# A change to a kernel

A Trainium2 kernel in raw Bass. Each change is traced through the code before it is run; then its result is given, and at the end why.

## The inputs

From the reference program:

~~~python
kernel_name = 'mk_vit_tower_d2_tok_img1024_r4_39a4b9'
~~~

The reference program's inputs, by name, type and shape:

~~~text
x: float32 [32, 3, 96, 96]
L0_tok_W: float32 [256, 768]
L0_tok_b: float32 [256]
L0_attn_wq: float32 [256, 256]
L0_attn_wk: float32 [256, 256]
L0_attn_wv: float32 [256, 256]
L0_attn_wo: float32 [256, 256]
L0_ffn_w1: float32 [1024, 256]
L0_ffn_conv_w: float32 [1024, 1, 3]
L0_ffn_conv_b: float32 [1024]
L0_ffn_w2: float32 [256, 1024]
L1_attn_a_params: float32 [128]
L1_attn_B_w: float32 [256, 256]
L1_attn_C_w: float32 [256, 256]
L1_attn_D: float32 [256]
L1_ffn_W_exp: float32 [256, 1024]
L1_ffn_b_exp: float32 [1024]
L1_ffn_up_weights: float32 [10, 512, 2, 2]
L1_ffn_up_bias: float32 [1024]
L1_ffn_down_weights: float32 [10, 512, 2, 2]
L1_ffn_W_con: float32 [1024, 256]
L1_ffn_b_con: float32 [256]
L1_ffn_down_bias: float32 [256]
~~~

## The kernel

This version passes the check below. Parts that the changes do not touch are left out, as marked.

~~~python
from contextlib import ExitStack
import numpy as np
import concourse.bass as bass
from concourse import mybir
F32 = mybir.dt.float32
BF16 = mybir.dt.bfloat16
I32 = mybir.dt.int32
ALU = mybir.AluOpType
ACT = mybir.ActivationFunctionType
AX_X = mybir.AxisListType.X
P = 128
IMGS, SIDE, PATCH, CH = 32, 96, 16, 3
T = (SIDE // PATCH) ** 2
NTOK = IMGS * T
NT = NTOK // P
D = 256
DC = D // P
IN = PATCH * PATCH * CH
INC = IN // P
H, DK = 16, 16
HID = 1024
HC = HID // P
G = 4
GT = NTOK // G
GI = IMGS // G
QUADS = IMGS // 4
Q0 = T - 32
NEG = -1.0e30
ROUND = 1.5 * 2.0**23
EPS = 1e-5
LOGB = 7
TILES_OF_GROUP = [-(-GT * (g + 1) // P) for g in range(G)]
LN_GROUPS = [(0 if g == 0 else TILES_OF_GROUP[g - 1], TILES_OF_GROUP[g]) for g in range(G)]
HALF_TILES = [TILES_OF_GROUP[1], NT]
DOWN_BLOCKS = {2 * HC - 4: (0, 1), 2 * HC - 3.5: (2,), 2 * HC - 3: (3,), 2 * HC - 2.5: (4,), 2 * HC - 2: (5,), 2 * HC - 1.5: (6, 7)}
UP_TURNS = {0: 4, 6: 2, 7: 3}
UP_PARTS = [(0, NTOK // 2 // P * P), (NTOK // 2 // P * P, NTOK)]
UP_GROUPS = [(0, 4), (4, 6), (6, NT)]
STATE_TILES = [(GT * g // P, GT * (g + 1) // P) for g in range(G)]
DVE_TAPS = (1, 3, 5, 7)
POOL_TILES = [1, 3, 5, 7]
SCALE_BATCHES = [(0, NTOK // 2 // P), (NTOK // 2 // P, 6), (6, NT)]
TILES_AFTER = {3: LN_GROUPS[2], 6: LN_GROUPS[3]}
TRIPLES = [(c, 3 * k, min(3, 8 - 3 * k)) for c in range(2) for k in range(3)]
BIG = [t for t in TRIPLES if t[2] == 3]
SMALL = [t for t in TRIPLES if t[2] == 2]
STEP_QUADS = [*range(QUADS // 2), None, *range(QUADS // 2, QUADS)]
STEPS = len(STEP_QUADS)
QKV_ORDER = [(0, 1, 2)] * (G - 1) + [(0, 2, 1)]
FIRST = STEP_QUADS.index(None)
def pool_taps_before(n):
    return sum(k not in DVE_TAPS for k in range(n))
def pair_blocks(stage):
    s = 1 << (stage - LOGB)
    return [(p // s * 2 * s + p % s, p // s * 2 * s + p % s + s) for p in range(4)]
def vit_tower(nc, d, out):
    with ExitStack() as ctx:
        def sb(name, shape, dt=F32):
            return ctx.enter_context(nc.sbuf_tensor(name, shape, dt))
        def sem(name):
            return ctx.enter_context(nc.semaphore(name))
        wide = ctx.enter_context(nc.psum_tensor("wide", [P, 4, 512], F32))
        rows_pair = ctx.enter_context(nc.psum_tensor("rows", [P, 2, 512], F32))
        rows = [rows_pair[:, i, :] for i in range(2)]
        turn = [ctx.enter_context(nc.psum_tensor(f"turn{i}", [P, 512], F32)) for i in range(2)]
        h = sb("h", [P, NT, D])
        u = sb("u", [P, NT, D])
        xT = sb("xT", [P, DC, NTOK])
        xTb = xT[:, 0, :].bitcast(BF16).rearrange("p (c t) -> p c t", c=DC)
        def projection_bank(j):
            return rows[j % 2][:, 0:D]
        def frequency_banks(g):
            return wide[:, 2 * (g % 2):2 * (g % 2) + 2, 0:GT]
        def up_banks(n):
            if n < HC:
                return [wide[:, n % 2, 0:UP_PARTS[0][1]]]
            size = (UP_PARTS[1][1] - UP_PARTS[1][0]) // 2
            return [wide[:, 2 * ((n + 1) % 2) + q, 0:size] for q in range(2)]
        def state_bank(j):
            return rows[(j + 1) % 2][:, 0:D]
        def tok_bank(j):
            return (*rows, *turn)[j % 4][:, 0:D]
        region_x = sb("region_x", [P, NT * INC * P])
        region_h = sb("region_h", [P, HC * NTOK])
# ... lines 85 to 87 left out
        def view(region, start, *shape):
            n = int(np.prod(shape))
            v = region[:, start:start + n]
            if len(shape) == 1:
                return v
            names = "abcd"[:len(shape)]
            return v.rearrange(f"p ({' '.join(names)}) -> p {' '.join(names)}",
                               **{k: s for k, s in zip(names[1:], shape[1:])})
        x_in = view(region_x, 0, NT, INC, P)
        k2 = view(region_x, 0, DC, 2, NTOK)
        hq = region_x[:, 0:HC * NTOK // 2].bitcast(BF16).rearrange("p (m t) -> p m t", m=HC)
        down_tab = view(region_x, 0, 2032)
        con_a = view(region_x, 2032, HC, D)
# ... lines 101 to 137 left out
        w2q = sb("w2q", [P, HC, D], BF16)
        fb = sb("fb", [P, DC, D])
        cf = sb("cf", [P, DC, D])
        w_up = sb("w_up", [P, DC, HID])
        consts = sb("consts", [P, d["consts"].shape[1]])
        vecs = sb("vecs", [P, d["vecs"].shape[1]])
        sines = sb("sines", [P, P])
        bias_tok = sb("bias_tok", [P, D])
        d_row = sb("d_row", [P, D])
        con_bias = sb("con_bias", [P, 2, D])
        ones = sb("ones", [P, P])
        scan_mask = sb("scan_mask", [P, 2 * GT])
        vbd = [sb(f"vbd{i}", [P, DC, 4, 8 * (DK + 1)]) for i in range(2)]
        vbd4 = sb("vbd4", [P, DC, 4, 8 * (DK + 1)])
        vm4 = sb("vm4", [P, DC, 4, P])
        sm4 = sb("sm4", [P, H, 32])
        inv_rows = sb("inv_rows", [P, NTOK])
        identb = sb("identb", [P, P], BF16)
        powers = sb("powers", [P, 2, T])
        powers_d = sb("powers_d", [P, 3, T])
        stat = sb("stat", [P, 2, 6])
        mv = sb("mv", [P, NT, 2])
        rs = sb("rs", [P, 4, NT])
        half_neg = sb("half_neg", [P, NT])
        neg_round = sb("neg_round", [P, 1])
        warm = sb("warm", [P, 1])
        diagonal = sb("diagonal", [P, DC, P])
        rstd = sb("rstd", [P, NT])
        shift = sb("shift", [P, NT])
        q_sc = sb("q_sc", [P, 6, NT])
        mx = sb("mx", [P, H])
        rec = sb("rec", [P, H])
        tiny = sb("tiny", [P, 64])
        cw = sb("cw", [P, HC, 3])
        up_bias = sb("up_bias", [P, HC])
        w1_raw = w_up[:, :, :].rearrange("p c n -> p (c n)")
        w2_raw = view(region_e, 2048, 2048)
        w_qkv_flat = w_qkv[:, :, :, :].rearrange("p a k n -> p (a k n)")
        q_tmp = [view(region_w, 0, HC, P), view(w_qkv_flat, 0, HC, P)]
        spec = [region_r[:, 6 * 2 * GT:6 * 2 * GT + NTOK], view(region_w, HC * P, NTOK)]
        up_t = [inv_rows[:, 0:1024], sm4[:, :, :].rearrange("p h k -> p (h k)")]
        at = [0]
        def part(n):
            at[0] += n
            return consts[:, at[0] - n:at[0]]
        ident = part(P)
        cos_t, sin_t = part(T), part(T)
        k_mask, v_mask, v4_mask = part(2), part(3), part(4)
        causal, causal4 = part(T), part(32)
        ind3, ind4 = part(8), part(8)
        conv_w = vecs[:, 0:24].rearrange("p (m k) -> p m k", k=3)
        conv_b = vecs[:, 24:32]
        up_b = vecs[:, 32:40]
        x_up = vecs[:, 40:88].rearrange("p (s q r c) -> p s q r c", s=3, q=4, r=2)
        x_down = vecs[:, 88:136].rearrange("p (s q r c) -> p s q r c", s=3, q=4, r=2)
        names = """ld_wtok0 ld_wtok1 ld_wtok2 ld_consts ld_vecs ld_bias ld_qkv ld_w1 ld_w2 ld_ssm ld_wo ld_rows ld_up
            ld_down ld_con st_out
            dve act pool
            tok_ps tok_h ln_mv up_mv ln_rstd qk_swapped rope hb_ok ln_x lnq_x ln_ps ln_t qkv_ps qk_raw qk_cos rope_q rope_k v_mask
            sc_ps sc_sm sm_max sm_sub sm_exp vt_ps vt_sb pt_ps pt_sb o_ps o_on ot_ps ot_sb
            q4_ok vbd_ones
            wo_ps wo_h xq_ok xq_ps xq_t f1_ps f1_a f1_y0 f1_y1 f1_y f1_h2 mx_ok mx_ps mx_sc ms_ps ms_sb q_mul
            q2_ok f2_ps f2_h fb_ps fwd_g scan_ok bwd_a bwd_b spec_ok cf_ps cf_h
            up_ps up_g dn_ps dn_o
            w_sum w_tot w_clip w_ok cw_ok ssm_ps ssm_sb lam_ps lam_sb pow_ok bf_even bf_t bf_ps bf_z bf_across bf_mul bf_add bf_zz bf_tr bf_w
            dbf_u dbf_c dbf_ps dbf_w ones_ok mask_ok idb_ok diag_ok""".split()
        names += [f"ld_x{j}" for j in range(NT)]
        S = {n: sem(n) for n in names}
        count = {n: 0 for n in names}
        def inc(ins, name):
            count[name] += 1
            ins.then_inc(S[name], 1)
            return count[name]
        block = ctx.enter_context(nc.Block())
        def dve_program(dve):
            tt, ts, stt = dve.tensor_tensor, dve.tensor_scalar, dve.scalar_tensor_tensor
            def step(ins):
                dve.wait_ge(S["dve"], inc(ins, "dve"))
            def stats(j, name="ln_mv"):
                step(dve.bn_stats(stat[:, j % 2, :], h[:, j, :]))
                inc(dve.bn_aggr(mv[:, j, :], stat[:, j % 2, :]), name)
            def magnitudes(n):
                dve.wait_ge(S[("ld_w1", "ld_w2")[n]], 16)
                inc(dve.tensor_reduce(tiny[:, 2 + n:3 + n], (w1_raw, w2_raw)[n], AX_X, ALU.add, apply_absolute_value=True), "w_sum")
            def weight_scales():
                dve.wait_ge(S["w_tot"], 1)
                step(ts(tiny[:, 4:6], wide[:, 3, 0:2], 1.0 / (HID * D), 1e-5, ALU.mult, ALU.max))
                step(dve.reciprocal(tiny[:, 6:8], tiny[:, 4:6]))
                dve.wait_ge(S["ld_vecs"], 16)
                inc(ts(cw[:, :, :], conv_w, tiny[:, 4:5], None, ALU.mult), "cw_ok")
            def clip(n):
                w = (w1_raw, w2_raw)[n]
                step(ts(w, w, tiny[:, 6 + n:7 + n], 1.0, ALU.mult, ALU.min))
                inc(ts(w, w, -1.0, ROUND, ALU.max, ALU.add), "w_clip")
            def eigenvalues():
                om, om2, den, neg2 = (tiny[:, 8 + i:9 + i] for i in range(4))
# ... lines 234 to 246 left out
            def double_powers(m):
                pr_, pi_ = powers[:, 0, :], powers[:, 1, :]
                n = min(m, T - 1 - m)
                a, b = slice(1, n + 1), slice(m + 1, m + n + 1)
                cm, dm = pr_[:, m:m + 1], pi_[:, m:m + 1]
                ts(tiny[:, 16:16 + n], pi_[:, a], dm, None, ALU.mult)
                step(ts(tiny[:, 32:32 + n], pr_[:, a], dm, None, ALU.mult))
                stt(pr_[:, b], pr_[:, a], cm, tiny[:, 16:16 + n], ALU.mult, ALU.subtract)
                step(stt(pi_[:, b], pi_[:, a], cm, tiny[:, 32:32 + n], ALU.mult, ALU.add))
                if m + n == T - 1:
                    dve.tensor_copy(powers_d[:, 0, :], pi_)
                    inc(ts(powers_d[:, 1, :], pi_, -1.0, None, ALU.mult), "pow_ok")
# ... lines 259 to 270 left out
            def softmax(n):
                dst, mask, keys = (sm4[:, :, :], causal4, 32) if n == FIRST else (sm[n % 2], causal, T)
                dve.wait_ge(S["sc_ps"], n + 1)
                if n >= 2:
                    dve.wait_ge(S["sm_exp"], n - 1)
                for c in range(DC):
                    src = wide[:, :, c * 2 * keys:(c + 1) * 2 * keys].rearrange("p r (j k) -> p r j k", j=2)
                    k = inc(tt(dst[:, 8 * c:8 * c + 8, :].rearrange("p (r j) k -> p r j k", j=2), src,
                               mask.unsqueeze(1).unsqueeze(1).broadcast_to([P, 4, 2, keys]), ALU.add), "sc_sm")
                dve.wait_ge(S["sc_sm"], k)
                step(dve.tensor_reduce(mx[:, :], dst, AX_X, ALU.max))
                inc(tt(dst, dst, mx[:, :].unsqueeze(2).broadcast_to([P, H, keys]), ALU.subtract), "sm_sub")
            def paths(bufs, table, ups):
                cur = table[:, 0:16]
                at_f = 16
                for s in range(1, LOGB):
# ... lines 287 to 299 left out
                    at_f += 2 * n
                return ins
            def across(stage, dst, src, weight):
                blocks = pair_blocks(stage)
                for q, (a, b) in enumerate(blocks):
                    for r, o in enumerate((a, b)):
                        ins = ts(dst[:, o, :], src[:, b, :], weight(q, r, 1), None, ALU.mult)
                step(ins)
                for q, (a, b) in enumerate(blocks):
                    for r, o in enumerate((a, b)):
                        ins = stt(dst[:, o, :], src[:, a, :], weight(q, r, 0), dst[:, o, :], ALU.mult, ALU.add)
                return ins
            def across_up(lo, hi):
                for n in range(lo, hi):
                    q, r = divmod(n, 2)
                    a, b = pair_blocks(LOGB + 2)[q]
                    dve.wait_ge(S["bf_mul"], n + 1)
                    o = (a, b)[r]
                    ins = inc(stt(up_z[:, o, :], up_e[:, a, :], x_up[:, 2, q, r, 0:1], up_z[:, o, :], ALU.mult, ALU.add), "bf_add")
                if hi == HC:
                    dve.wait_ge(S["bf_add"], ins)
                    inc(tt(up_bias[:, :], up_z[:, :, D], up_b, ALU.add), "bf_zz")
            def images(ap):
                return ap.rearrange("p c (i t) -> p (c i) t", t=T)
            for g in range(G):
                cols = slice(g * GT, (g + 1) * GT)
# ... lines 326 to 351 left out
            def divide(n):
                o = rows[1][:, 0:H * 17].rearrange("p (h e) -> p h e", e=17)
                dve.wait_ge(S["o_ps"], n + 1)
                if n >= 2:
                    dve.wait_ge(S["ot_ps"], n - 1)
                step(dve.reciprocal(rec[:, :], o[:, :, 16]))
                inc(tt(on[n % 2], o[:, :, 0:DK], rec[:, :].unsqueeze(2).broadcast_to([P, H, DK]), ALU.mult), "o_on")
# ... lines 359 to 368 left out
            def quantise(g):
                lo, hi = LN_GROUPS[g]
                dve.wait_ge(S["lnq_x"], hi)
                step(dve.tensor_reduce(q_sc[:, 0, lo:hi], u[:, lo:hi, :], AX_X, ALU.max, apply_absolute_value=True))
                step(ts(q_sc[:, 3, lo:hi], q_sc[:, 0, lo:hi], 1e-5, 1.0 / 127.0, ALU.max, ALU.mult))
                step(dve.reciprocal(q_sc[:, 2, lo:hi], q_sc[:, 3, lo:hi]))
                for j in range(lo, hi):
                    ins = ts(u[:, j, :], u[:, j, :], q_sc[:, 2, j:j + 1], ROUND, ALU.mult, ALU.add)
                step(ins)
                for j in range(lo, hi):
                    inc(ts(xq[:, j, :], u[:, j, :], ROUND + 127.0, ROUND, ALU.min, ALU.subtract), "xq_ok")
            for j in range(NT):
                dve.wait_ge(S["wo_ps"], j + 1)
# ... lines 382 to 388 left out
            def dequantise(n):
                half = n // HC
                dve.wait_ge(S["f1_ps"], n + 1)
                if n >= 3:
                    dve.wait_ge(S["f1_y"], n - 2)
                if n % HC == 0:
                    dve.wait_ge(S["xq_t"], HALF_TILES[half])
                if n == 0:
                    dve.wait_ge(S["bf_tr"], HC)
                inc(tt(conv_a[n % 3].rearrange("p (q t) -> p q t", q=2), wide[:, 2 * (n % 2):2 * (n % 2) + 2, 0:GT],
                       inv_rows[:, 2 * GT * half:2 * GT * (half + 1)].rearrange("p (q t) -> p q t", q=2), ALU.mult), "f1_a")
            def convolve(n):
                m = n % HC
                a = conv_a[n % 3].rearrange("p (i t) -> p i t", t=T)
                y = conv_y[n % 3].rearrange("p (i t) -> p i t", t=T)
                if n in DVE_TAPS:
                    dve.wait_ge(S["f1_y0"], n + 1)
                    step(stt(y[:, :, 1:T], a[:, :, 0:T - 1], cw[:, m, 0:1], y[:, :, 1:T], ALU.mult, ALU.add))
                else:
                    dve.wait_ge(S["f1_y1"], pool_taps_before(n) + 1)
                inc(stt(y[:, :, 0:T - 1], a[:, :, 1:T], cw[:, m, 2:3], y[:, :, 0:T - 1], ALU.mult, ALU.add), "f1_y")
            def largest(batch, piece=0, pieces=1):
                lo, hi = (0, NTOK // 2) if batch == 0 else (max(NTOK // 2, SCALE_BATCHES[batch][0] * P), SCALE_BATCHES[batch][1] * P)
                lo, hi = lo + (hi - lo) * piece // pieces, lo + (hi - lo) * (piece + 1) // pieces
                dve.wait_ge(S["f1_h2"], HC if batch == 0 else 2 * HC)
                ins = dve.tensor_reduce(inv_rows[:, lo:hi], h2[:, :, lo:hi].rearrange("p m t -> p t m"), AX_X, ALU.max,
                                         apply_absolute_value=True)
                if piece == pieces - 1:
                    inc(ins, "mx_ok")
            def token_scales(batch):
                lo, hi = SCALE_BATCHES[batch]
                dve.wait_ge(S["mx_ps"], batch + 1)
                n = hi - lo
                step(dve.tensor_reduce(q_sc[:, 0, lo:hi], turn[0][:, 0:n * P].rearrange("p (j t) -> p j t", j=n), AX_X, ALU.max))
                step(ts(q_sc[:, 5, lo:hi], q_sc[:, 0, lo:hi], 1e-5, 1.0 / 127.0, ALU.max, ALU.mult))
                inc(dve.reciprocal(q_sc[:, 4, lo:hi], q_sc[:, 5, lo:hi]), "mx_sc")
                step(ts(q_sc[:, 1, lo:hi], q_sc[:, 5, lo:hi], tiny[:, 5:6], None, ALU.mult))
            def quantise_hidden(j):
                tile = slice(j * P, j * P + P)
                if j in POOL_TILES:
                    dve.wait_ge(S["q_mul"], POOL_TILES.index(j) + 1)
                else:
                    dve.wait_ge(S["ms_sb"], 1 + [lo <= j < hi for lo, hi in SCALE_BATCHES].index(True))
                    if j >= 2:
                        dve.wait_ge(S["q2_ok"], j - 1)
                    step(tt(q_tmp[j % 2], h2[:, :, tile], inv_rows[:, tile].unsqueeze(1).broadcast_to([P, HC, P]), ALU.mult))
                inc(ts(hq[:, :, tile], q_tmp[j % 2], ROUND, ROUND, ALU.add, ALU.subtract), "q2_ok")
            def add_projection(j):
                dve.wait_ge(S["f2_ps"], j + 1)
                n = inc(stt(h[:, j, :], projection_bank(j), q_sc[:, 1, j:j + 1], h[:, j, :], ALU.mult, ALU.add), "f2_h")
                dve.wait_ge(S["f2_h"], n)
                stats(j)
            dequantise(0)
            dequantise(1)
            for n in range(2 * HC):
                if n + 2 < 2 * HC:
                    dequantise(n + 2)
                convolve(n)
                if n == 1:
                    quantise(3)
                if HC <= n < HC + 3:
                    largest(0, n - HC, 3)
                if n == HC + 4:
                    token_scales(0)
            def powered(ap, table):
                return ap.unsqueeze(1).broadcast_to([P, table, T])
            def ph(ap):
                return ap.rearrange("p (i t) -> p i t", t=T)
            def rotate_back(g):
                t0, t1, t2 = ssm_t[3 * (g % 2):3 * (g % 2) + 3]
                b = frequency_banks(g)
                dve.wait_ge(S["fb_ps"], g + 1)
                if g == 0:
                    dve.wait_ge(S["f1_h2"], 2 * HC)
                if g >= 2:
                    dve.wait_ge(S["spec_ok"], g - 1)
                tt(t0.rearrange("p c (i t) -> p c i t", t=T), b.rearrange("p c (i t) -> p c i t", t=T),
                   powers[:, 0, :].unsqueeze(1).unsqueeze(1).broadcast_to([P, 2, GI, T]), ALU.mult)
                tt(ph(t1[:, 0]), ph(b[:, 1]), powered(powers_d[:, 0, :], GI), ALU.mult)
                n = inc(tt(ph(t1[:, 1]), ph(b[:, 0]), powered(powers_d[:, 1, :], GI), ALU.mult), "fwd_g")
                dve.wait_ge(S["fwd_g"], n)
                step(tt(t0, t0, t1, ALU.add))
                if g >= 2:
                    dve.wait_ge(S["bwd_b"], g - 1)
                n = inc(dve.tensor_tensor_scan(t2.rearrange("p c t -> p (c t)"), scan_mask[:, :],
                                               t0.rearrange("p c t -> p (c t)"), 0.0, ALU.mult, ALU.add), "scan_ok")
                dve.wait_ge(S["scan_ok"], n)
                inc(tt(t0.rearrange("p c (i t) -> p c i t", t=T), t2.rearrange("p c (i t) -> p c i t", t=T),
                       powers[:, 0, :].unsqueeze(1).unsqueeze(1).broadcast_to([P, 2, GI, T]), ALU.mult), "bwd_a")
            def rotate_forth(g):
                t0, t1, t2 = ssm_t[3 * (g % 2):3 * (g % 2) + 3]
                dve.wait_ge(S["bwd_a"], g + 1)
                dve.wait_ge(S["bwd_b"], g + 1)
                for c in range(2):
                    ins = tt(spec[c][:, g * GT:(g + 1) * GT], t0[:, c], t1[:, c], ALU.add)
                inc(ins, "spec_ok")
            def add_states(lo, hi):
                for j in range(lo, hi):
                    dve.wait_ge(S["cf_ps"], j + 1)
                    n = inc(tt(h[:, j, :], state_bank(j), h[:, j, :], ALU.add), "cf_h")
                    dve.wait_ge(S["cf_h"], n)
                    stats(j, "up_mv")
            largest(1)
            quantise_hidden(0)
            quantise_hidden(1)
            token_scales(1)
            quantise_hidden(2)
            add_projection(0)
            largest(2)
            quantise_hidden(3)
            add_projection(1)
            token_scales(2)
            quantise_hidden(4)
            add_projection(2)
            add_projection(3)
            quantise_hidden(5)
            add_projection(4)
            quantise_hidden(6)
            add_projection(5)
            quantise_hidden(7)
            rotate_back(0)
            add_projection(6)
            quantise_hidden(8)
            add_projection(7)
            rotate_forth(0)
            add_projection(8)
            rotate_back(1)
            rotate_forth(1)
            add_states(0, 4)
            rotate_back(2)
            rotate_back(3)
            rotate_forth(2)
            rotate_forth(3)
            add_states(4, NT)
            dve.wait_ge(S["ld_down"], 16 * LOGB)
            dve.wait_ge(S["bf_tr"], HC)
            inc(paths(down_u, down_tab, False), "dbf_u")
            dve.wait_ge(S["ld_con"], 16)
            for n, (dst, src) in enumerate(((con_b, con_a), (con_a, con_b), (con_b, con_a))):
                ins = across(LOGB + 2 - n, dst, src, lambda q, r, c: x_down[:, 2 - n, q, c, r:r + 1])
                if n < 2:
                    step(ins)
                else:
                    inc(ins, "dbf_c")
            for j in range(NT):
                dve.wait_ge(S["dn_ps"], j + 1)
                dve.wait_ge(S["hb_ok"], j + 1)
                inc(tt(u[:, j, :], rows[j % 2][:, 0:D], h[:, j, :], ALU.add), "dn_o")
        block.vector(dve_program)
        @block.sync
        def _(sp):
            def load_x(*tiles):
                for j in tiles:
                    sp.dma_start(x_in[:, j], d["x"][j].rearrange("p (k t) -> p k t", k=INC)).then_inc(S[f"ld_x{j}"], 16)
# ... lines 543 to 568 left out
            for s in range(LOGB):
# ... lines 570 to 573 left out
                at_f += n
            sp.wait_ge(S["f2_ps"], NT)
            sp.dma_start(con_a, d["w_con"].rearrange("p (b n) -> p b n", b=HC)).then_inc(S["ld_con"], 16)
            at_f = 0
# ... lines 578 to 588 left out
        def _(pe):
            mm = pe.matmul
            def ln_transposes(s, wait_free):
                for j in range(NT):
                    n = max(s - 1, 0) * NT + j
                    pe.wait_ge(S["ln_x"], n + 1)
                    if n >= 2:
                        pe.wait_ge(S["ln_t"], n - 1)
                    for c in range(DC):
                        ins = pe.transpose(turn[n % 2][:, c * P:c * P + P], u[:, j, c * P:c * P + P], ident)
                    inc(ins, "ln_ps")
                    yield j
# ... lines 601 to 677 left out
            def value_turn(n, c):
                pe.wait_ge(S["v_mask"], G)
                if 2 * n + c:
                    pe.wait_ge(S["vt_sb"], 2 * n + c)
                for i in range(4):
                    if n == FIRST:
                        ins = pe.transpose(rows[0][:, i * P:i * P + P], vm4[:, c, i, :], ident)
                    else:
                        ins = pe.transpose(rows[0][0:3 * T, i * P:i * P + P], vm[:, c, 4 * STEP_QUADS[n] + i, :], ident)
                inc(ins, "vt_ps")
# ... lines 688 to 706 left out
            def weigh(n):
# ... lines 708 to 713 left out
                for c, k, nh in [(c, 4 * k, 4) for c in range(DC) for k in range(2)] if n == FIRST else TRIPLES:
                    for i in range(4):
# ... lines 716 to 718 left out
                        else:
                            pt = ptb[n % 2][:, BIG.index((c, k, nh))] if nh == 3 else pts[n % 2][:, SMALL.index((c, k, nh))]
                            pt = pt[0:nh * T, 32 * i:32 * i + 32]
                            values = vbd[n % 2][0:nh * T, c, i, k * 17:(k + nh) * 17]
# ... lines 723 to 726 left out
            def out_turn(n):
                pe.wait_ge(S["o_on"], n + 1)
                if n == STEPS - 2:
                    pe.wait_ge(S["pt_sb"], STEPS)
                if n:
                    pe.wait_ge(S["ot_sb"], n)
                for c in range(DC):
                    ins = pe.transpose(turn[1][:, 256 + c * P:256 + c * P + P], on[n % 2][:, 8 * c:8 * c + 8, :], ident)
                inc(ins, "ot_ps")
            def butterfly_up(lo, hi):
                for b in range(lo, hi):
                    if b == 0:
                        pe.wait_ge(S["bf_t"], 1)
                        pe.wait_ge(S["ld_up"], 16 * (1 + LOGB))
                    if b >= 2:
                        pe.wait_ge(S["bf_z"], b - 1)
                    inc(mm(turn[b % 2][:, 0:D + 1], up_t[0][:, b * P:b * P + P], up_e[:, b, 0:D + 1], start=True, stop=True), "bf_ps")
# ... lines 744 to 781 left out
            def input_turn(lo, hi):
                for j in range(lo, hi):
                    pe.wait_ge(S["xq_ok"], j + 1)
                    if j >= 2:
                        pe.wait_ge(S["xq_t"], j - 1)
                    tb = turn[j % 2][:, 0:P].bitcast(BF16)
                    for c in range(DC):
                        pe.transpose(tb[:, c * P:c * P + P], xq[:, j, c * P:c * P + P], identb[:, :])
                    inc(mm(turn[j % 2][:, 256:256 + P], q_sc[:, 3, j:j + 1].broadcast_to([P, P]), ident, start=True, stop=True), "xq_ps")
# ... lines 791 to 799 left out
                    g = 2 * half + q
                    for k in range(DC):
                        ins = mm(wide[:, 2 * (n % 2) + q, 0:GT], w1q[:, k, m * P:m * P + P], xTb[:, k, g * GT:(g + 1) * GT],
                                 start=k == 0, stop=k == DC - 1)
                inc(ins, "f1_ps")
            def magnitude_turn(batch):
                lo, hi = SCALE_BATCHES[batch]
                pe.wait_ge(S["mx_ok"], batch + 1)
                if batch == 0:
                    pe.wait_ge(S["xq_t"], NT)
                else:
                    pe.wait_ge(S["mx_sc"], batch)
                for j in range(lo, hi):
                    ins = pe.transpose(turn[0][:, (j - lo) * P:(j - lo + 1) * P], inv_rows[:, j * P:j * P + P], ident)
                inc(ins, "mx_ps")
            def scale_rows(batch):
                lo, hi = SCALE_BATCHES[batch]
                pe.wait_ge(S["mx_sc"], batch + 1)
                if batch:
                    pe.wait_ge(S["ms_sb"], batch)
                for j in range(lo, hi):
                    ins = mm(turn[1][:, (j - lo) * P:(j - lo + 1) * P], q_sc[:, 4, j:j + 1].broadcast_to([P, P]), ident,
                             start=True, stop=True)
                inc(ins, "ms_ps")
            def project(j):
                pe.wait_ge(S["q2_ok"], j + 1)
                if j >= 2:
                    pe.wait_ge(S["f2_h"], j - 1)
                if j == 0:
                    pe.wait_ge(S["bf_w"], HC)
                for m in range(HC):
                    ins = mm(projection_bank(j), hq[:, m, j * P:j * P + P], w2q[:, m, :], start=m == 0, stop=m == HC - 1)
                inc(ins, "f2_ps")
            input_turn(0, HALF_TILES[0])
            for n in range(2 * HC):
                if n in TILES_AFTER:
                    input_turn(*TILES_AFTER[n])
                expand(n)
                if n == HC + 5:
                    magnitude_turn(0)
                if n == HC + 7:
                    scale_rows(0)
            tr = ln_transposes(2, None)
            done = 0
            def freq(g):
                nonlocal done
                while done < TILES_OF_GROUP[g]:
                    next(tr)
                    done += 1
                pe.wait_ge(S["ln_t"], NT + done)
                if g >= 2:
                    pe.wait_ge(S["fwd_g"], g - 1)
                for c in range(2):
                    for k in range(DC):
                        ins = mm(frequency_banks(g)[:, c, :], fb[:, k, c * P:c * P + P], xT[:, k, g * GT:(g + 1) * GT],
                                 start=k == 0, stop=k == DC - 1)
                inc(ins, "fb_ps")
            def states(lo, hi):
                for j in range(lo, hi):
                    pe.wait_ge(S["spec_ok"], -(-P * (j + 1) // GT))
                    pe.wait_ge(S["f2_h"], NT if j else NT - 1)
                    if j >= 2:
                        pe.wait_ge(S["cf_h"], j - 1)
                    if j == 0:
                        pe.wait_ge(S["diag_ok"], 1)
# ... lines 865 to 867 left out
                    ins = mm(state_bank(j), spec[1][:, j * P:j * P + P], cf[:, 1, :], start=False, stop=True)
                    inc(ins, "cf_ps")
            magnitude_turn(1)
            project(0)
# ... lines 872 to 889 left out
            def butterfly_down(b):
                if b == 0:
                    pe.wait_ge(S["dbf_u"], 1)
                    pe.wait_ge(S["dbf_c"], 1)
                    pe.wait_ge(S["cf_h"], NT)
                if b >= 2:
                    pe.wait_ge(S["dbf_w"], b - 1)
                inc(mm(rows[b % 2][:, 0:D], down_u[0][:, b * P:b * P + P], con_b[:, b, :], start=True, stop=True), "dbf_ps")
            up_turns = ln_transposes(3, None)
            for part, (t0, t1) in enumerate(UP_PARTS):
# ... lines 900 to 903 left out
                for m in range(HC):
                    n = part * HC + m
                    if n < 2:
                        pe.wait_ge(S["fwd_g"], G - 1)
                    elif part == 0:
                        pe.wait_ge(S["up_g"], n - 1)
                    elif m == 0:
                        pe.wait_ge(S["fwd_g"], G)
                    elif m == 1:
                        pe.wait_ge(S["up_g"], HC)
# ... lines 914 to 933 left out
            pe.wait_ge(S["dbf_w"], HC)
            for j in range(NT):
                pe.wait_ge(S["up_g"], HC if j < UP_PARTS[0][1] // P else 2 * HC)
                if j >= 2:
                    pe.wait_ge(S["dn_o"], j - 1)
                for m in range(HC):
                    ins = mm(rows[j % 2][:, 0:D], h2[:, m, j * P:j * P + P], con_w[:, m, :], start=m == 0, stop=m == HC - 1)
                inc(ins, "dn_ps")
        @block.scalar
        def _(act):
            def normalise(s, g):
                act.wait_ge(S["ln_rstd"], s * G + g + 1)
                for j in range(*(UP_GROUPS if s == 3 else LN_GROUPS)[g]):
                    inc(act.activation(u[:, j, :], h[:, j, :], ACT.Identity, bias=shift[:, j:j + 1], scale=rstd[:, j:j + 1]),
                        "lnq_x" if s == 1 else "ln_x")
            def ln_evacuate(s):
                for j in range(NT):
                    n = max(s - 1, 0) * NT + j
                    act.wait_ge(S["ln_ps"], n + 1)
                    inc(act.activation(xT[:, :, j * P:j * P + P], turn[n % 2][:, 0:D].rearrange("p (c t) -> p c t", c=DC), ACT.Copy), "ln_t")
                    yield j
            def ternary(n):
                w, wq = ((w1_raw, w1q[:, :, :]), (w2_raw, w2q[:, :, :]))[n]
                act.wait_ge(S["w_clip"], n + 1)
                inc(act.activation(wq.rearrange("p a b -> p (a b)"), w, ACT.Identity, bias=neg_round[:, :]), "w_ok")
            act.wait_ge(S["pool"], 4)
            act.activation(warm[:, :], warm[:, :], ACT.Exp)
            for g in range(G - 1):
                normalise(0, g)
            for c in range(DC):
                act.wait_ge(S["ssm_ps"], 2 * (c + 1))
                inc(act.activation(fb[:, c, :], wide[:, c, 0:D], ACT.Copy), "ssm_sb")
            for c in range(DC):
                act.wait_ge(S["ssm_ps"], 4 + 2 * (c + 1))
                inc(act.activation(cf[:, c, :], wide[:, 2 + c, 0:D], ACT.Copy), "ssm_sb")
            tr = ln_evacuate(0)
            done = n = 0
            while done < TILES_OF_GROUP[0]:
                next(tr)
                done += 1
            normalise(0, G - 1)
            for g in range(G):
                for a in QKV_ORDER[g]:
                    while a == 2 and g + 1 < G and done < TILES_OF_GROUP[g + 1]:
                        next(tr)
                        done += 1
                    act.wait_ge(S["qkv_ps"], n + 1)
                    if a < 2:
                        i = 2 * g + a
                        if i >= 2:
                            act.wait_ge(S["qk_cos"], i - 1)
# ... lines 985 to 1000 left out
            def values(n, c):
                keys = P if n == FIRST else 3 * T
                act.wait_ge(S["vt_ps"], 2 * n + c + 1)
                act.wait_ge(S["vbd_ones"], 3)
                if n >= 2:
                    act.wait_ge(S["o_ps"], n - 1)
                inc(act.activation((vbd4 if n == FIRST else vbd[n % 2])[0:keys, c, :, :].rearrange("p o (h e) -> p o h e", e=17)[:, :, :, 0:16],
                                   rows[0][0:keys, :].rearrange("p (o h e) -> p o h e", o=4, e=16), ACT.Copy), "vt_sb")
            def exponent(n):
                act.wait_ge(S["sm_sub"], n + 1)
                if n >= 2:
                    act.wait_ge(S["pt_ps"], n - 1)
                if n != FIRST:
                    inc(act.activation(pr[n % 2], sm[n % 2], ACT.Exp, scale=DK ** -0.5), "sm_exp")
                else:
                    inc(act.activation(p4, sm4[:, :, :], ACT.Exp, scale=DK ** -0.5), "sm_exp")
            def weights(n):
                act.wait_ge(S["pt_ps"], n + 1)
                if n == FIRST:
                    act.wait_ge(S["ot_ps"], n - 1)
                    inc(act.activation(pt4, turn[0][:, :].rearrange("p (g t) -> p g t", g=4), ACT.Copy), "pt_sb")
                    return
                if n >= 2:
                    act.wait_ge(S["o_ps"], n - 1)
                act.activation(ptb[n % 2][0:3 * T], turn[0][0:3 * T, :].rearrange("p (g t) -> p g t", g=4), ACT.Copy)
                if n >= 2:
                    act.wait_ge(S["ot_ps"], n - 1)
                inc(act.activation(pts[n % 2][0:2 * T], turn[1][0:2 * T, 0:256].rearrange("p (g t) -> p g t", g=2), ACT.Copy), "pt_sb")
            def out_evacuate(n):
                act.wait_ge(S["ot_ps"], n + 1)
                quad = STEP_QUADS[n]
                if quad is None:
                    dst = oT[:, :, :].rearrange("p c (i t) -> p c i t", t=T)[:, :, :, 0:Q0]
                else:
                    dst = oT[:, :, 4 * quad * T:4 * (quad + 1) * T].rearrange("p c (i t) -> p c i t", t=T)[:, :, :, Q0:T]
                inc(act.activation(dst, turn[1][:, 256:512].rearrange("p (c i t) -> p c i t", c=DC, t=Q0 if quad is None else T - Q0), ACT.Copy), "ot_sb")
            def butterfly_up(lo, hi):
                for b in range(lo, hi):
                    act.wait_ge(S["bf_ps"], b + 1)
                    inc(act.activation(up_e[:, b, 0:D + 1], turn[b % 2][:, 0:D + 1], ACT.Copy), "bf_z")
# ... lines 1041 to 1062 left out
            def taps(n):
                m = n % HC
                act.wait_ge(S["f1_a"], n + 1)
                act.wait_ge(S["cw_ok"], 1)
                if n >= 3:
                    act.wait_ge(S["f1_h2"], n - 2)
                ins = act.activation(conv_y[n % 3], conv_a[n % 3], ACT.Identity, bias=conv_b[:, m:m + 1], scale=cw[:, m, 1:2])
                if n in DVE_TAPS:
                    inc(ins, "f1_y0")
                    return
                if pool_taps_before(n) >= 2:
                    act.wait_ge(S["f1_y1"], pool_taps_before(n) - 1)
                inc(act.activation(conv_t[pool_taps_before(n) % 2], conv_a[n % 3], ACT.Copy, scale=cw[:, m, 0:1]), "f1_y0")
            def silu(n):
                half, m = divmod(n, HC)
                act.wait_ge(S["f1_y"], n + 1)
                inc(act.activation(h2[:, m, 2 * GT * half:2 * GT * (half + 1)], conv_y[n % 3], ACT.Silu), "f1_h2")
            def input_evacuate(lo, hi):
                for j in range(lo, hi):
                    act.wait_ge(S["xq_ps"], j + 1)
                    if j == 0:
                        act.wait_ge(S["wo_ps"], NT)
                    act.activation(xTb[:, :, j * P:j * P + P], turn[j % 2][:, 0:P].bitcast(BF16).rearrange("p (c t) -> p c t", c=DC), ACT.Copy)
                    inc(act.activation(inv_rows[:, j * P:j * P + P], turn[j % 2][:, 256:256 + P], ACT.Copy), "xq_t")
            def scale_evacuate(batch):
                lo, hi = SCALE_BATCHES[batch]
                act.wait_ge(S["ms_ps"], batch + 1)
                inc(act.activation(inv_rows[:, lo * P:hi * P], turn[1][:, 0:(hi - lo) * P], ACT.Copy), "ms_sb")
            input_evacuate(*LN_GROUPS[0])
            normalise(1, 2)
            input_evacuate(*LN_GROUPS[1])
            normalise(1, 3)
            taps(0)
            taps(1)
            for n in range(2 * HC):
                if n + 2 in TILES_AFTER:
                    input_evacuate(*TILES_AFTER[n + 2])
                if n + 2 < 2 * HC:
                    taps(n + 2)
                silu(n)
                if n == HC + 6:
                    scale_evacuate(0)
            scale_evacuate(1)
            tr = ln_evacuate(2)
            scale_evacuate(2)
            for g in range(G):
                normalise(2, g)
                for _ in range(*LN_GROUPS[g]):
                    next(tr)
            tr = ln_evacuate(3)
            normalise(3, 0)
            for _ in range(UP_TURNS[0]):
                next(tr)
            def fold_evacuate(b):
                act.wait_ge(S["dbf_ps"], b + 1)
                inc(act.activation(con_w[:, b, :], rows[b % 2][:, 0:D], ACT.Copy), "dbf_w")
            for part, (t0, t1) in enumerate(UP_PARTS):
                for m in range(HC):
                    n = part * HC + m
                    for b in DOWN_BLOCKS.get(n - 0.5, ()):
                        fold_evacuate(b)
                    act.wait_ge(S["up_ps"], n + 1)
                    act.wait_ge(S["bf_zz"], 1)
                    if part == 0:
                        dst, src = h2[:, m, t0:t1], up_banks(n)[0]
                    else:
                        size = (t1 - t0) // 2
                        dst = h2[:, m, t0:t1].rearrange("p (q t) -> p q t", q=2)
                        src = wide[:, 2 * ((n + 1) % 2):2 * ((n + 1) % 2) + 2, 0:size]
                    inc(act.activation(dst, src, ACT.Gelu, bias=up_bias[:, m:m + 1]), "up_g")
                    if n in (2, 4):
                        normalise(3, n // 2)
                    for _ in range(UP_TURNS.get(n + 1, 0)):
                        next(tr)
                    for b in DOWN_BLOCKS.get(n, ()):
                        fold_evacuate(b)
        @block.gpsimd
        def _(pool):
            inc(pool.memset(ones[:, :], 1.0), "ones_ok")
            inc(pool.memset(half_neg[:, :], -0.5), "pool")
            inc(pool.memset(scan_mask[:, :], 1.0), "pool")
            inc(pool.memset(neg_round[:, :], -ROUND), "pool")
            inc(pool.memset(warm[:, :], 0.0), "pool")
            pool.wait_ge(S["pool"], 4)
            inc(pool.memset(scan_mask[:, :].rearrange("p (i t) -> p i t", t=T)[:, :, 0:1], 0.0), "mask_ok")
            pool.wait_ge(S["ld_consts"], 16)
            inc(pool.tensor_copy(identb[:, :], ident), "idb_ok")
            def indicators(buf, ind):
                v = buf[:, :, :, :].rearrange("p c o (h e) -> p (c o) h e", e=17)
                return pool.tensor_copy(v[:, :, :, 16], ind.unsqueeze(1).broadcast_to([P, 8, 8]))
            inc(indicators(vbd[0], ind3), "vbd_ones")
            inc(indicators(vbd[1], ind3), "vbd_ones")
            inc(indicators(vbd4, ind4), "vbd_ones")
            def deviations(s, groups=range(G)):
                for g in groups:
                    lo, hi = (UP_GROUPS if s == 3 else LN_GROUPS)[g]
                    if s == 3:
                        pool.wait_ge(S["up_mv"], hi)
                    else:
                        pool.wait_ge(S["ln_mv"], s * NT + hi)
                    pool.tensor_scalar(rs[:, 1, lo:hi], mv[:, lo:hi, 0], -1.0, None, ALU.mult)
                    n = inc(pool.tensor_scalar(rs[:, 0, lo:hi], mv[:, lo:hi, 1], EPS, None, ALU.add), "pool")
                    pool.wait_ge(S["pool"], n)
                    ins = pool.tensor_tensor(rstd[:, lo:hi], rs[:, 0, lo:hi], half_neg[:, lo:hi], ALU.pow)
                    n = inc(ins, "pool")
                    pool.wait_ge(S["pool"], n)
                    inc(pool.tensor_tensor(shift[:, lo:hi], rs[:, 1, lo:hi], rstd[:, lo:hi], ALU.mult), "ln_rstd")
            deviations(0)
            for i in range(2 * G):
# ... lines 1172 to 1185 left out
            def scaled(dst, src, weight):
                return pool.tensor_tensor(dst, src, weight.broadcast_to([P, D + 2]), ALU.mult)
            n = 0
            for stage, (dst, src) in enumerate(((up_z, up_e), (up_e, up_z), (up_z, up_e))):
# ... lines 1190 to 1194 left out
                            inc(scaled(dst[:, o, :], src[:, b, :], x_up[:, stage, q, r, 1:2]), "bf_mul")
                        continue
                    if n:
                        pool.wait_ge(S["bf_across"], n)
                    for r, o in enumerate((a, b)):
                        scaled(dst[:, o, :], src[:, b, :], x_up[:, stage, q, r, 1:2])
                        ins = scaled(up_tmp[:, r, :], src[:, a, :], x_up[:, stage, q, r, 0:1])
                    n = inc(ins, "bf_across")
                    pool.wait_ge(S["bf_across"], n)
                    for r, o in enumerate((a, b)):
                        n = inc(pool.tensor_tensor(dst[:, o, :], dst[:, o, :], up_tmp[:, r, :], ALU.add), "bf_across")
            pool.wait_ge(S["ld_rows"], 48)
            inc(pool.tensor_tensor(diagonal[:, :, :], d_row[:, :].rearrange("p (k n) -> p k n", k=DC),
                                   ident.unsqueeze(1).broadcast_to([P, DC, P]), ALU.mult), "diag_ok")
            inc(pool.tensor_tensor(con_bias[:, 0, :], con_bias[:, 0, :], con_bias[:, 1, :], ALU.add), "pool")
            deviations(1)
            for n in range(2 * HC):
                if n in DVE_TAPS:
                    continue
                y = conv_y[n % 3].rearrange("p (i t) -> p i t", t=T)[:, :, 1:T]
                pool.wait_ge(S["f1_y0"], n + 1)
                inc(pool.tensor_tensor(y, y, conv_t[pool_taps_before(n) % 2].rearrange("p (i t) -> p i t", t=T)[:, :, 0:T - 1], ALU.add), "f1_y1")
            def scale_hidden(j):
                tile = slice(j * P, j * P + P)
                pool.wait_ge(S["ms_sb"], 1 + [lo <= j < hi for lo, hi in SCALE_BATCHES].index(True))
                pool.wait_ge(S["q2_ok"], j - 1)
                inc(pool.tensor_tensor(q_tmp[j % 2], h2[:, :, tile], inv_rows[:, tile].unsqueeze(1).broadcast_to([P, HC, P]),
                                       ALU.mult), "q_mul")
            def ph(ap):
                return ap.rearrange("p (i t) -> p i t", t=T)
            def rotate_forth(g):
                t0, t1, t2 = ssm_t[3 * (g % 2):3 * (g % 2) + 3]
                pool.wait_ge(S["scan_ok"], g + 1)
                pool.tensor_tensor(ph(t1[:, 0]), ph(t2[:, 1]), powers_d[:, 1, :].unsqueeze(1).broadcast_to([P, GI, T]), ALU.mult)
                inc(pool.tensor_tensor(ph(t1[:, 1]), ph(t2[:, 0]), powers_d[:, 0, :].unsqueeze(1).broadcast_to([P, GI, T]), ALU.mult), "bwd_b")
            scale_hidden(1)
            scale_hidden(3)
            scale_hidden(5)
            deviations(2, [0])
            deviations(2, [1])
            scale_hidden(7)
            rotate_forth(0)
            deviations(2, [2, 3])
            rotate_forth(1)
            deviations(3, [0])
            rotate_forth(2)
            rotate_forth(3)
            deviations(3, [1, 2])
            for j in range(NT):
                pool.wait_ge(S["ln_x"], 2 * NT + j + 1)
                inc(pool.tensor_tensor(h[:, j, :], h[:, j, :], con_bias[:, 0, :], ALU.add), "hb_ok")
def chunked(w):
    k, n = w.shape
    return np.ascontiguousarray(w.reshape(k // P, P, n).transpose(1, 0, 2).reshape(P, -1))
def shape_constants():
    ch = np.arange(P)
    t = np.arange(T, dtype=np.float32)
    freqs = (1.0 / np.float32(10000.0) ** (np.arange(0, DK, 2, dtype=np.float32) / np.float32(DK))).astype(np.float32)
    angles = np.outer(t, freqs).astype(np.float32)
    cos, sin = np.cos(angles).astype(np.float32), np.sin(angles).astype(np.float32)
    pair = ch % DK // 2
    sign = np.where(ch % 2 == 0, -1.0, 1.0)[:, None]
    head = ch // DK
    row, octet_row, key32 = ch % 32 + Q0, ch % 32, np.arange(32)
    k = np.arange(T)
    causal = np.where(k[None] <= row[:, None], 0.0, NEG)
    same = key32[None] // Q0 == octet_row[:, None] // Q0
# ... lines 1262 to 1279 left out
    sines = -2 * np.sin(2 * np.pi * (((np.arange(P)[:, None] + 1) * f) % D) / D)
    return consts, dft.astype(np.float32), inverse.astype(np.float32), sines.astype(np.float32)
def lay_out(i):
    a = {k: np.asarray(v) for k, v in i.items()}
# ... lines 1284 to 1315 left out
    out["vecs"] = np.concatenate([
        a["L0_ffn_conv_w"].reshape(HC, P, 3).transpose(1, 0, 2).reshape(P, 24), a["L0_ffn_conv_b"].reshape(HC, P).T,
        a["L1_ffn_up_bias"].reshape(HC, P).T, cross["up"], cross["down"]], axis=1)
    return {k: np.ascontiguousarray(v) for k, v in out.items()}
def kernel(**inputs):
    import concourse.bacc as bacc
    from concourse.bass_utils import run_bass_kernel_spmd
    nc = bacc.Bacc("TRN2", target_bir_lowering=False, num_devices=1)
    arrays = lay_out(inputs)
    d = {k: nc.dram_tensor(f"in_{k}", v.shape, mybir.dt.from_np(v.dtype), kind="ExternalInput").ap() for k, v in arrays.items()}
    out = nc.dram_tensor("out", (NTOK, D), F32, kind="ExternalOutput").ap()
    vit_tower(nc, d, out)
    r = run_bass_kernel_spmd(nc, [{f"in_{k}": v for k, v in arrays.items()}], core_ids=[0])
    return r.results[0]["out"].reshape(IMGS, T, D)
~~~

## The check

Each version is built for the chip and then run in the instruction-level simulator with its race detector on. The run must end, and the outputs must be finite and agree with the reference within bounds. A version can fail by a data race, a semaphore race, a deadlock, NaN or inf, wrong values, a read of memory that it has not written, or a refusal by the build. The simulator fills memory that was never written with NaN and refuses most reads of bytes that still belong to an earlier tile.

## Change 1, to the kernel above

~~~diff
--- before.py
+++ after.py
@@ -38,7 +38,8 @@
 UP_GROUPS = [(0, 4), (4, 6), (6, NT)]
 STATE_TILES = [(GT * g // P, GT * (g + 1) // P) for g in range(G)]
 DVE_TAPS = (1, 3, 5, 7)
-POOL_TILES = [1, 3, 5, 7]
+POOL_TILES = [1, 3, 5, 7, 8]
+ACT_TILES = [7, 8]
 SCALE_BATCHES = [(0, NTOK // 2 // P), (NTOK // 2 // P, 6), (6, NT)]
 TILES_AFTER = {3: LN_GROUPS[2], 6: LN_GROUPS[3]}
 TRIPLES = [(c, 3 * k, min(3, 8 - 3 * k)) for c in range(2) for k in range(3)]
@@ -48,6 +49,10 @@
 STEPS = len(STEP_QUADS)
 QKV_ORDER = [(0, 1, 2)] * (G - 1) + [(0, 2, 1)]
 FIRST = STEP_QUADS.index(None)
+def rounded(sems, j):
+    if j in ACT_TILES:
+        return sems["q2_act"], ACT_TILES.index(j) + 1
+    return sems["q2_ok"], sum(i not in ACT_TILES for i in range(j + 1))
 def pool_taps_before(n):
     return sum(k not in DVE_TAPS for k in range(n))
 def pair_blocks(stage):
@@ -160,6 +165,7 @@
         rs = sb("rs", [P, 4, NT])
         half_neg = sb("half_neg", [P, NT])
         neg_round = sb("neg_round", [P, 1])
+        pos_round = sb("pos_round", [P, 1])
         warm = sb("warm", [P, 1])
         diagonal = sb("diagonal", [P, DC, P])
         rstd = sb("rstd", [P, NT])
@@ -197,7 +203,7 @@
             sc_ps sc_sm sm_max sm_sub sm_exp vt_ps vt_sb pt_ps pt_sb o_ps o_on ot_ps ot_sb
             q4_ok vbd_ones
             wo_ps wo_h xq_ok xq_ps xq_t f1_ps f1_a f1_y0 f1_y1 f1_y f1_h2 mx_ok mx_ps mx_sc ms_ps ms_sb q_mul
-            q2_ok f2_ps f2_h fb_ps fwd_g scan_ok bwd_a bwd_b spec_ok cf_ps cf_h
+            q2_ok q2_sum q2_act f2_ps f2_h fb_ps fwd_g scan_ok bwd_a bwd_b spec_ok cf_ps cf_h
             up_ps up_g dn_ps dn_o
             w_sum w_tot w_clip w_ok cw_ok ssm_ps ssm_sb lam_ps lam_sb pow_ok bf_even bf_t bf_ps bf_z bf_across bf_mul bf_add bf_zz bf_tr bf_w
             dbf_u dbf_c dbf_ps dbf_w ones_ok mask_ok idb_ok diag_ok""".split()
@@ -430,7 +436,7 @@
                 else:
                     dve.wait_ge(S["ms_sb"], 1 + [lo <= j < hi for lo, hi in SCALE_BATCHES].index(True))
                     if j >= 2:
-                        dve.wait_ge(S["q2_ok"], j - 1)
+                        dve.wait_ge(*rounded(S, j - 2))
                     step(tt(q_tmp[j % 2], h2[:, :, tile], inv_rows[:, tile].unsqueeze(1).broadcast_to([P, HC, P]), ALU.mult))
                 inc(ts(hq[:, :, tile], q_tmp[j % 2], ROUND, ROUND, ALU.add, ALU.subtract), "q2_ok")
             def add_projection(j):
@@ -505,10 +511,8 @@
             add_projection(4)
             quantise_hidden(6)
             add_projection(5)
-            quantise_hidden(7)
             rotate_back(0)
             add_projection(6)
-            quantise_hidden(8)
             add_projection(7)
             rotate_forth(0)
             add_projection(8)
@@ -822,7 +826,7 @@
                              start=True, stop=True)
                 inc(ins, "ms_ps")
             def project(j):
-                pe.wait_ge(S["q2_ok"], j + 1)
+                pe.wait_ge(*rounded(S, j))
                 if j >= 2:
                     pe.wait_ge(S["f2_h"], j - 1)
                 if j == 0:
@@ -956,7 +960,7 @@
                 w, wq = ((w1_raw, w1q[:, :, :]), (w2_raw, w2q[:, :, :]))[n]
                 act.wait_ge(S["w_clip"], n + 1)
                 inc(act.activation(wq.rearrange("p a b -> p (a b)"), w, ACT.Identity, bias=neg_round[:, :]), "w_ok")
-            act.wait_ge(S["pool"], 4)
+            act.wait_ge(S["pool"], 5)
             act.activation(warm[:, :], warm[:, :], ACT.Exp)
             for g in range(G - 1):
                 normalise(0, g)
@@ -1088,6 +1092,11 @@
                 lo, hi = SCALE_BATCHES[batch]
                 act.wait_ge(S["ms_ps"], batch + 1)
                 inc(act.activation(inv_rows[:, lo * P:hi * P], turn[1][:, 0:(hi - lo) * P], ACT.Copy), "ms_sb")
+            def round_hidden(j):
+                act.wait_ge(S["q_mul"], POOL_TILES.index(j) + 1)
+                n = inc(act.activation(q_tmp[j % 2], q_tmp[j % 2], ACT.Identity, bias=pos_round[:, :]), "q2_sum")
+                act.wait_ge(S["q2_sum"], n)
+                inc(act.activation(hq[:, :, j * P:j * P + P], q_tmp[j % 2], ACT.Identity, bias=neg_round[:, :]), "q2_act")
             input_evacuate(*LN_GROUPS[0])
             normalise(1, 2)
             input_evacuate(*LN_GROUPS[1])
@@ -1107,6 +1116,9 @@
             scale_evacuate(2)
             for g in range(G):
                 normalise(2, g)
+                if g == 1:
+                    for j in ACT_TILES:
+                        round_hidden(j)
                 for _ in range(*LN_GROUPS[g]):
                     next(tr)
             tr = ln_evacuate(3)
@@ -1142,8 +1154,9 @@
             inc(pool.memset(half_neg[:, :], -0.5), "pool")
             inc(pool.memset(scan_mask[:, :], 1.0), "pool")
             inc(pool.memset(neg_round[:, :], -ROUND), "pool")
+            inc(pool.memset(pos_round[:, :], ROUND), "pool")
             inc(pool.memset(warm[:, :], 0.0), "pool")
-            pool.wait_ge(S["pool"], 4)
+            pool.wait_ge(S["pool"], 5)
             inc(pool.memset(scan_mask[:, :].rearrange("p (i t) -> p i t", t=T)[:, :, 0:1], 0.0), "mask_ok")
             pool.wait_ge(S["ld_consts"], 16)
             inc(pool.tensor_copy(identb[:, :], ident), "idb_ok")
@@ -1217,7 +1230,8 @@
             def scale_hidden(j):
                 tile = slice(j * P, j * P + P)
                 pool.wait_ge(S["ms_sb"], 1 + [lo <= j < hi for lo, hi in SCALE_BATCHES].index(True))
-                pool.wait_ge(S["q2_ok"], j - 1)
+                if j >= 2:
+                    pool.wait_ge(*rounded(S, j - 2))
                 inc(pool.tensor_tensor(q_tmp[j % 2], h2[:, :, tile], inv_rows[:, tile].unsqueeze(1).broadcast_to([P, HC, P]),
                                        ALU.mult), "q_mul")
             def ph(ap):
@@ -1233,6 +1247,7 @@
             deviations(2, [0])
             deviations(2, [1])
             scale_hidden(7)
+            scale_hidden(8)
             rotate_forth(0)
             deviations(2, [2, 3])
             rotate_forth(1)
~~~

### Trace

1. The diff, hunk by hunk.
- POOL_TILES gains 8. ACT_TILES is [7, 8]. `rounded(sems, j)` maps a tile to a semaphore and a value.
- A new SBUF tensor `pos_round` [P, 1] fp32, and semaphores `q2_sum` and `q2_act`.
- DVE: the wait in `quantise_hidden` goes through `rounded`, and the calls for tiles 7 and 8 go.
- PE: `project(j)` waits through `rounded`.
- ACT: the start wait on `pool` goes from 4 to 5. New `round_hidden(7)` and `(8)` follow `normalise(2, 1)`; they touch `q_tmp[1]`, `q_tmp[0]` and `hq`.
- Pool: one more memset, start wait 5, `scale_hidden` waits through `rounded`, and `scale_hidden(8)` is added after `scale_hidden(7)`.

2. Values of `rounded`. For j = 0..6 it gives `q2_ok` at j+1; j = 7 gives `q2_act` 1 and j = 8 gives `q2_act` 2. DVE makes seven `q2_ok` increments, tiles 0..6 in order. No call asks for `q2_ok` above 7: DVE tile 2 asks 1, tile 4 asks 3, tile 6 asks 5; Pool tile 3 asks 2, tile 5 asks 4, tile 7 asks 6, tile 8 asks 7. Tile 1 now has no such wait where it formerly waited for 0, which is equal.

3. `q_mul`. Pool increments in the order 1, 3, 5, 7, 8. DVE waits 1, 2, 3 for tiles 1, 3, 5; ACT waits `POOL_TILES.index(j) + 1`, 4 and 5. Each semaphore involved has one incrementing engine: `q_mul` Pool, `q2_ok` DVE, `q2_sum` and `q2_act` ACT. No wait can be met by a different increment.

4. Does the `pool` count match? Memsets with "pool": half_neg, scan_mask, neg_round, pos_round, warm, which is 5. The scan_mask rewrite on Pool follows the wait for 5, and ACT's first use of `warm` follows its own wait for 5. `pos_round` is the fourth, so ACT sees it written long before `round_hidden`. The later printed waits use the count returned by `inc`. No printed line waits for a literal 4 any longer.

5. Are the `q_tmp` slots safe? Slot 1: tile 5 is scaled by Pool and read by DVE, which raises `q2_ok` to 6; Pool tile 7 waits for 6. Slot 0: tile 6 is scaled and read by DVE, giving 7; Pool tile 8 waits for 7. ACT reads slot 1 only after `q_mul` 4 and slot 0 after 5. `q_tmp[0]` is region_w floats 0..1023 and `spec[1]` starts at HC*P = 1024, so DVE's `rotate_forth` write lies clear of the new late access. `spec[0]` lies in region_r.

6. The ACT pair has a same-engine read after write through `q_tmp`. `act.wait_ge(S["q2_sum"], n)` uses the completion of the first activation, n = 1 then 2, which is the form that the Trainium skill's VectorE page calls for when it says that a pipeline drain does not protect a dependent read. The in-place first activation has identical input and output patterns.

7. Is the rounding the same? The first activation gives x + 1.5·2^23 stored as fp32, which rounds to an integer. The second adds -ROUND exactly and writes bf16, exact for magnitudes up to 127. The Trainium skill's ScalarE page gives the affine as one fp32 fused multiply-add, with scale 1 here. DVE's two-op form gave the same integers. Bias operands are [P, 1] in SBUF; all shapes are [P, 8, 128]. ACT may write SBUF bf16.

8. Inputs of the new Pool work: tile 8 reads `h2` and `inv_rows` columns 1024..1151. Batch 2 is tiles 6..8, and the wait is `ms_sb` 3, incremented by the ACT copy that writes those columns, after all silu writes of `h2`. Later `h2` writes are ACT's Gelu, after ACT itself waited for `q_mul` 5.

9. Readers of `hq` tiles 7 and 8. PE waits `q2_act` 1 and 2. Older accesses of region_x reach ACT through DVE's `q2_ok`, then Pool's `q_mul`. The con_a load into region_x waits `f2_ps` at NT, which follows project(8). The second load loop, also after that wait in program order, fills down_tab. The overlap with `hq` closes.

10. Is there a cycle through ACT? Groups are (0,3), (3,5), (5,7), (7,9). ACT reaches round_hidden(7) after `normalise(2, 0)`, evacuating tiles 0..2, and `normalise(2, 1)`. The last needs `ln_rstd` 10, hence Pool's `deviations(2, [1])`, hence `ln_mv` 23, hence add_projection(4). Pool then does tile 7 (`q2_ok` 6) and tile 8 (`q2_ok` 7). DVE reaches 7 in quantise_hidden(6), right after add_projection(4). None of these needs project(7).

11. Evacuation of tiles 0..2 needs PE's transposes, issued inside `freq(0)`. Does PE run freq(0) before project(7)? The call order between project(0) and butterfly_down is left out. The original DVE order places rotate_back(0), waiting `fb_ps` 1, before add_projection(6). Formerly project(8) needed `f2_h` 7, so freq(0) had to precede project(8). Against project(7) the old dependencies allow both orders: only with freq(0) after project(7) would PE wait on ACT and ACT on PE. DVE asks for `fb_ps` before the result of project(6), which makes the early place the natural one, but the printed lines do not settle it.

12. If PE ran freq(1) before project(7), its transposes of tiles 3 and 4 would need evacuations after round_hidden(8). Step 10 shows that round_hidden does not depend on PE past project(4), so no cycle arises there.

13. DVE after the removal: add_projection(5), rotate_back(0), add_projection(6), (7), rotate_forth(0), (8). The removed calls took away the waits on `q_mul` 4 and `q2_ok` 6 and 7. add_projection(7) waits `f2_ps` 8, which PE raises after `q2_act` 1, so order is carried transitively. rotate_forth(0) needs Pool's `bwd_b` 1, placed after scale_hidden(8), which waits only for values already reached. PE's project(8) needs `f2_h` 7, reached by add_projection(6) with no wait on tile 8.

14. Correction to the breadth of step 13: rotate_back(0) could now start before Pool and ACT finish tiles 7 and 8. It writes `ssm_t`, whose definition is left out; `spec[0]` starting at 6*2*GT in region_r suggests that `ssm_t` fills the floats before it, apart from `q_tmp`, `h2` and `inv_rows`. No overlap appears in the printed lines.

15. Space grows by one [P, 1] tensor and two semaphores, to about 123 of the 256 that the Trainium skill gives.

16. Weighing. No certain fault is found. The riskiest new access is Pool's write of `q_tmp[0]` for tile 8, closed by the wait for `q2_ok` 7. The open risk is a deadlock if the unprinted PE order puts project(7) ahead of freq(0). The printed lines favour a pass.

Verdict before the run: it passes the check (chance of passing: 80 in 100).

### Result

The version passed the check.

## Why change 1 passed

A near version failed with a data race:

~~~text
RaceCondition: Single-core race (core 0)
READ(warm) without proper synchronization with prior op WRITE(warm) which is Pool instruction #10, but this READ is only synchronized with Pool instructions through #9.
Prior Instruction I-3192 :  PL Memset out=[dt.float32@warm_set:[[1, 128], [1, 1]]] mode=Const constant=0  update:S[pool]++1
Current Instruction I-2604 : ACT Activation wait:S[pool]>=4 out=[dt.float32@warm_set:[[1, 128], [1, 1]]] in=[dt.float32@warm_set:[[1, 128], [1, 1]], 0, 1, 0] func=ActivationFunctionType.Exp 
~~~

From that version to this one:

~~~diff
--- before.py
+++ after.py
@@ -961,5 +961,5 @@
                 act.wait_ge(S["w_clip"], n + 1)
                 inc(act.activation(wq.rearrange("p a b -> p (a b)"), w, ACT.Identity, bias=neg_round[:, :]), "w_ok")
-            act.wait_ge(S["pool"], 4)
+            act.wait_ge(S["pool"], 5)
             act.activation(warm[:, :], warm[:, :], ACT.Exp)
             for g in range(G - 1):
@@ -1157,5 +1157,5 @@
             inc(pool.memset(pos_round[:, :], ROUND), "pool")
             inc(pool.memset(warm[:, :], 0.0), "pool")
-            pool.wait_ge(S["pool"], 4)
+            pool.wait_ge(S["pool"], 5)
             inc(pool.memset(scan_mask[:, :].rearrange("p (i t) -> p i t", t=T)[:, :, 0:1], 0.0), "mask_ok")
             pool.wait_ge(S["ld_consts"], 16)
~~~

Adding `inc(pool.memset(pos_round[:, :], ROUND), "pool")` ahead of the `warm` memset moves `warm` from the fourth to the fifth increment of `pool`. The order is half_neg, scan_mask, neg_round, pos_round, warm. ACT's first operation reads and writes `warm`, so its threshold must cover the fifth: `act.wait_ge(S["pool"], 5)`.

The near version kept 4 there. Its message shows exactly that: `ACT Activation wait:S[pool]>=4` reads `warm_set`, the prior write is Pool instruction #10 (I-3192), and the wait reaches only #9. In the kernel before the change, four increments stood there with `warm` last, so the wait for 4 protected it.

The rule is a count in the code, confirmed by the message: a wait on a shared counter covers only as many increments as its value.

The rest also holds. `rounded` gives `q2_ok` 1 to 7 for tiles 0 to 6 and `q2_act` 1 and 2 for tiles 7 and 8. Pool overwrites `q_tmp[1]` after `q2_ok` 6 and `q_tmp[0]` after 7. ACT waits for `q2_sum` between its two activations. The left-out PE order did not deadlock in the simulator. No chip run is shown.

The trace in hindsight. The forecast was right. Step 4 decided it: it counted five memsets, put `warm` last and matched both waits of 5.

Step 12 says "round_hidden does not depend on PE past project(4)". ACT first evacuates tiles 0..2, as steps 10 and 11 state, so it also needs the transposes of these three tiles inside `freq(0)`, whose place is not printed.

Step 13 lists "the waits on `q_mul` 4 and `q2_ok` 6 and 7". The removed calls held `q_mul` 4 for tile 7, and `ms_sb` 3 and `q2_ok` 7 for tile 8; `q2_ok` 6 was not among them.

Steps 9 and 14 guessed at left-out loads and at `ssm_t`. Step 11 rested on the left-out PE order; the pass settles its deadlock doubt for the simulator.

To carry over. When an increment is inserted into a run of increments on a shared semaphore, recount the position of every later producer in that run and check each fixed wait value against it, on other engines too.
